# A change to a kernel

A Trainium2 kernel in raw Bass. Each change is traced through the code before it is run; then its result is given, and at the end why.

## The inputs

From the reference program:

~~~python
kernel_name = 'mk_dlrm_tower_d1_rec_r8_1dcc26'
~~~

The reference program's inputs, by name, type and shape:

~~~text
dense_ctx: float32 [512, 16]
ids: int32 [512, 32]
tbl_0: float32 [12500, 256]
tbl_1: float32 [1250, 256]
tbl_2: float32 [12500, 256]
tbl_3: float32 [1000, 256]
tbl_4: float32 [12500, 256]
tbl_5: float32 [1250, 256]
tbl_6: float32 [1250, 256]
tbl_7: float32 [1250, 256]
tbl_8: float32 [1250, 256]
tbl_9: float32 [12500, 256]
tbl_10: float32 [12500, 256]
tbl_11: float32 [1250, 256]
tbl_12: float32 [1000, 256]
tbl_13: float32 [1000, 256]
tbl_14: float32 [1250, 256]
tbl_15: float32 [1250, 256]
tbl_16: float32 [12500, 256]
tbl_17: float32 [12500, 256]
tbl_18: float32 [1250, 256]
tbl_19: float32 [1000, 256]
tbl_20: float32 [12500, 256]
tbl_21: float32 [1250, 256]
tbl_22: float32 [1250, 256]
tbl_23: float32 [1250, 256]
tbl_24: float32 [1000, 256]
tbl_25: float32 [1250, 256]
tbl_26: float32 [1250, 256]
tbl_27: float32 [1250, 256]
tbl_28: float32 [1000, 256]
tbl_29: float32 [1000, 256]
tbl_30: float32 [1000, 256]
tbl_31: float32 [1250, 256]
W_top1: float32 [512, 512]
b_top1: float32 [512]
W_top2: float32 [512, 256]
b_top2: float32 [256]
W_top3: float32 [256, 1]
~~~

## The kernel

This version passes the check below.

~~~python
from contextlib import ExitStack
import concourse.bass as bass
import numpy as np
from concourse import mybir
F32 = mybir.dt.float32
I32 = mybir.dt.int32
ALU = mybir.AluOpType
ACT = mybir.ActivationFunctionType
P = 128
B = 512
F = 32
D = 256
KD = D // P
CTX = 16
H1, H2 = 512, 256
KH1, KH2 = H1 // P, H2 // P
J = P // F
TILES = B // J
PAIRS = TILES // 2
UNIT = 8
UNITS = TILES // UNIT
RING = 16
XT_RING = 8
S = F // 2
Q = 4
MM = S // Q
N = 256
WARM = 16
PARTS = [(UNIT * u, UNIT) for u in range(UNITS - 1)] + [(TILES - 8, 4), (TILES - 4, 4)]
LAST_PART = len(PARTS) - 1
BATCHES = [(0, 64, 8), (64, 64, 17)]
LAST = len(BATCHES) - 1
TURN = [(first + tiles) // 2 + 2 for first, tiles, _ in BATCHES]
CELLS = [(j, q) for j in range(J) for q in range(Q)]
DVE_CELLS, ACT_CELLS = CELLS[:9], CELLS[9:]
LANE = np.arange(F)[:, None]
SLOT = np.arange(S)[None, :]
TAKES_UPPER = np.where(LANE < S, LANE >= SLOT, LANE - S < SLOT)
def part_of(tile):
    return next(i for i, (first, tiles) in enumerate(PARTS) if first <= tile < first + tiles)
def ends_part(p):
    return next((i for i, (first, tiles) in enumerate(PARTS) if 2 * p + 2 == first + tiles), None)
def samples(batch):
    first, tiles, _ = BATCHES[batch]
    return slice(first * J, (first + tiles) * J)
def count(batch):
    return BATCHES[batch][1] * J
def dlrm_tower(nc, table, ids, eye, takes_upper, ctx_t, w1z, w1c, b1, w2, b2, w3, y):
    with ExitStack() as stack:
        def sbuf(name, shape, dt=F32):
            return stack.enter_context(nc.sbuf_tensor(name, shape, dt))
        def psum(name, shape):
            return stack.enter_context(nc.psum_tensor(name, shape, F32))
        def sem(name):
            return stack.enter_context(nc.semaphore(name))
        ids_sb = sbuf("ids_sb", [P, B // J + 1], I32)
        row_number = sbuf("row_number", [P, B // J], I32)
        rows = sbuf("rows", [P, RING, D])
        identity = sbuf("identity", [P, P])
        b1_sb = sbuf("b1_sb", [P, KH1])
        b2_sb = sbuf("b2_sb", [P, KH2])
        w3_sb = sbuf("w3_sb", [P, KH2])
        upper_sb = sbuf("upper_sb", [P, UNIT, S], I32)
        xt = sbuf("xt", [P, XT_RING, 2, KD, P])
        slots = sbuf("slots", [P, 2, UNIT, F])
        z = sbuf("z", [P, MM, B])
        ctx_sb = sbuf("ctx_sb", [CTX, B])
        w1c_sb = sbuf("w1c_sb", [CTX, H1])
        w1z_sb = sbuf("w1z_sb", [P, MM, H1])
        w2_sb = sbuf("w2_sb", [P, KH1, H2])
        h1_sb = sbuf("h1_sb", [P, KH1, N])
        h2_sb = sbuf("h2_sb", [P, KH2, N])
        y_sb = sbuf("y_sb", [1, B])
        xt_ps = [psum(f"xt_ps{i}", [P, 2, KD, P]) for i in range(2)]
        gram_ps = [psum(f"gram_ps{i}", [P, UNIT, J, F]) for i in range(2)]
        mlp_ps = [psum(f"mlp_ps{i}", [P, 2, N]) for i in range(2)]
        ids_loaded = sem("ids_loaded")
        identity_loaded = sem("identity_loaded")
        upper_loaded = sem("upper_loaded")
        ctx_loaded = sem("ctx_loaded")
        w1_loaded = sem("w1_loaded")
        b1_loaded = sem("b1_loaded")
        b2_loaded = sem("b2_loaded")
        w3_loaded = sem("w3_loaded")
        w2_loaded = sem("w2_loaded")
        numbered = sem("numbered")
        rows_landed = [sem(f"rows_landed{i}") for i in range(RING)]
        transposed = sem("pairs_transposed")
        xt_ready = [sem("xt_even_ready"), sem("xt_odd_ready")]
        gram_ready = sem("gram_pairs_ready")
        blocks_ready = sem("blocks_ready")
        slots_ready = sem("slots_ready")
        z_dve = sem("z_dve")
        z_act = sem("z_act")
        h1_done = sem("h1_done")
        h1_ready = sem("h1_ready")
        h2_done = sem("h2_done")
        h2_ready = sem("h2_ready")
        y_done = sem("y_done")
        y_ready = sem("y_ready")
        y_stored = sem("y_stored")
        def h1_ps(batch, n):
            if batch == LAST and n < 2:
                return xt_ps[n][:].rearrange("p i k c -> p (i k c)")[:, 0:count(batch)]
            if batch == LAST:
                return gram_ps[n - 2][:, UNIT // 2:UNIT].rearrange("p g j f -> p (g j f)")[:, 0:count(batch)]
            return mlp_ps[n % 2][:, n // 2, 0:count(batch)]
        def h2_ps(batch, n):
            return mlp_ps[n][:, 0, 0:count(batch)]
        def y_ps(batch):
            return mlp_ps[0][0:1, 1, 0:count(batch)]
        block = stack.enter_context(nc.Block())
        @block.sync
        def _(sp):
            sp.dma_start(ids_sb[:], ids).then_inc(ids_loaded, 16)
            sp.dma_start(identity[:], eye).then_inc(identity_loaded, 16)
            sp.wait_ge(transposed, 1)
            sp.dma_start(upper_sb[:], takes_upper).then_inc(upper_loaded, 16)
            sp.dma_start(ctx_sb[:], ctx_t).then_inc(ctx_loaded, 16)
            sp.dma_start(w1c_sb[:], w1c).then_inc(ctx_loaded, 16)
            sp.dma_start(w1z_sb[:], w1z).then_inc(w1_loaded, 16)
            sp.dma_start(b1_sb[:], b1).then_inc(b1_loaded, 16)
            sp.dma_start(w2_sb[:], w2.rearrange("(k p) n -> p k n", p=P)).then_inc(w2_loaded, 16)
            sp.dma_start(b2_sb[:], b2).then_inc(b2_loaded, 16)
            sp.dma_start(w3_sb[:], w3).then_inc(w3_loaded, 16)
            sp.wait_ge(y_ready, LAST + 1)
            sp.dma_start(y.rearrange("b o -> o b"), y_sb[:]).then_inc(y_stored, 16)
            sp.wait_ge(y_stored, 16)
        @block.gpsimd
        def _(pool):
            pool.wait_ge(numbered, 1)
            for n in range(TILES):
                if n >= RING and n % 2 == 0:
                    pool.wait_ge(transposed, (n - RING) // 2 + 1)
                nc.gpsimd.indirect_dma_start(
                    rows[:, n % RING, :], None, table,
                    bass.IndirectOffsetOnAxis(ap=row_number[:, n:n + 1], axis=0),
                ).then_inc(rows_landed[n % RING], 16)
        def copy_pair(engine, copy, p):
            if p >= XT_RING:
                engine.wait_ge(gram_ready, p - XT_RING + 1)
            engine.wait_ge(transposed, p + 1)
            copy(xt[:, p % XT_RING], xt_ps[p % 2][:]).then_inc(xt_ready[p % 2], 1)
        def take_blocks(engine, copy, quadrants, i):
            first, tiles = PARTS[i]
            engine.wait_ge(gram_ready, (first + tiles) // 2)
            if i >= 2:
                engine.wait_ge(z_dve, i - 1)
                engine.wait_ge(z_act, i - 1)
            for j in quadrants:
                last = copy(slots[F * j:F * j + F, i % 2, 0:tiles, :],
                            gram_ps[i % 2][F * j:F * j + F, 0:tiles, j, :])
            last.then_inc(blocks_ready, 1)
        def spread(engine, copy, cells, done, i):
            first, tiles = PARTS[i]
            engine.wait_ge(slots_ready, i + 1)
            to = z[:].rearrange("p m (g j) -> p m g j", j=J)
            for j, q in cells:
                held = slots[F * j:F * j + F, i % 2, 0:tiles, 0:S].rearrange("p g (m q) -> p m g q", q=Q)
                last = copy(to[F * q:F * q + F, :, first:first + tiles, j], held[:, :, :, q])
            last.then_inc(done, 1)
        @block.vector
        def _(dve):
            def take_upper(i):
                _, tiles = PARTS[i]
                dve.wait_ge(upper_loaded, 16)
                dve.wait_ge(blocks_ready, 2 * (i + 1))
                nc.vector.copy_predicated(slots[:, i % 2, 0:tiles, 0:S], upper_sb[:, 0:tiles, :],
                                          slots[:, i % 2, 0:tiles, S:F]).then_inc(slots_ready, 1)
            def relu2(batch, n):
                dve.wait_ge(b2_loaded, 16)
                dve.wait_ge(h2_done, batch * KH2 + (n + 1))
                nc.vector.tensor_scalar(h2_sb[:, n, 0:count(batch)], h2_ps(batch, n), b2_sb[:, n:n + 1], 0.0,
                                        ALU.add, ALU.max).then_inc(h2_ready, 1)
            def keep_y(batch):
                dve.wait_ge(y_done, batch + 1)
                nc.vector.tensor_copy(y_sb[0:1, samples(batch)], y_ps(batch)).then_inc(y_ready, 1)
            def part(i):
                take_blocks(dve, nc.vector.tensor_copy, (0, 1), i)
                take_upper(i)
                spread(dve, nc.vector.tensor_copy, DVE_CELLS, z_dve, i)
            dve.wait_ge(ids_loaded, 16)
            nc.vector.tensor_tensor(row_number[:], ids_sb[:, 0:B // J],
                                    ids_sb[:, B // J:B // J + 1].broadcast_to([P, B // J]), ALU.add).then_inc(numbered, 1)
            for p in range(PAIRS):
                if p % 2 == 0:
                    copy_pair(dve, nc.vector.tensor_copy, p)
                if p and ends_part(p - 1) is not None:
                    part(ends_part(p - 1))
                for batch in range(LAST):
                    if p == TURN[batch] + 1:
                        for n in range(KH2):
                            relu2(batch, n)
                    if p == TURN[batch] + 2:
                        keep_y(batch)
            part(LAST_PART)
            for n in range(KH2):
                relu2(LAST, n)
            keep_y(LAST)
        @block.scalar
        def _(act):
            def relu1(batch):
                act.wait_ge(b1_loaded, 16)
                for n in range(KH1):
                    act.wait_ge(h1_done, batch * KH1 + (n + 1))
                    nc.scalar.activation(h1_sb[:, n, 0:count(batch)], h1_ps(batch, n), ACT.Relu,
                                         bias=b1_sb[:, n:n + 1]).then_inc(h1_ready, 1)
            def part(i):
                take_blocks(act, nc.scalar.copy, (2, 3), i)
                spread(act, nc.scalar.copy, ACT_CELLS, z_act, i)
            for p in range(PAIRS):
                if p and ends_part(p - 1) is not None:
                    part(ends_part(p - 1))
                if p % 2 == 1:
                    copy_pair(act, nc.scalar.copy, p)
                for batch in range(LAST):
                    if p == TURN[batch]:
                        relu1(batch)
            part(LAST_PART)
            relu1(LAST)
        @block.tensor
        def _(pe):
            def transposes(p):
                if p >= 2:
                    pe.wait_ge(xt_ready[p % 2], p // 2)
                for i in range(2):
                    n = 2 * p + i
                    pe.wait_ge(rows_landed[n % RING], 16 * (n // RING + 1))
                    for k in range(KD):
                        last = nc.tensor.transpose(xt_ps[p % 2][:, i, k, :], rows[:, n % RING, k * P:(k + 1) * P],
                                                   identity[:])
                last.then_inc(transposed, 1)
            def gram(p):
                part = part_of(2 * p)
                first, _ = PARTS[part]
                pe.wait_ge(xt_ready[p % 2], p // 2 + 1)
                if 2 * p == first and part >= 2:
                    pe.wait_ge(blocks_ready, 2 * (part - 1))
                for i in range(2):
                    g = 2 * p + i - first
                    for k in range(KD):
                        x = xt[:, p % XT_RING, i, k, :]
                        last = nc.tensor.matmul(gram_ps[part % 2][:, g].rearrange("p j f -> p (j f)"), x, x,
                                                start=(k == 0), stop=(k == KD - 1))
                last.then_inc(gram_ready, 1)
            def context(batch):
                pe.wait_ge(ctx_loaded, 32)
                if batch == LAST:
                    pe.wait_ge(xt_ready[0], PAIRS // 2)
                    pe.wait_ge(xt_ready[1], PAIRS // 2)
                    pe.wait_ge(blocks_ready, 2 * (LAST_PART - 1))
                if batch:
                    pe.wait_ge(y_ready, batch)
                for n in range(KH1):
                    own_bank = batch == LAST or n < 2
                    nc.tensor.matmul(h1_ps(batch, n), w1c_sb[:, n * P:(n + 1) * P],
                                     ctx_sb[:, samples(batch)], start=own_bank, stop=False, skip_group_check=True)
            def z_complete(batch):
                pe.wait_ge(w1_loaded, 16)
                pe.wait_ge(z_dve, BATCHES[batch][2])
                pe.wait_ge(z_act, BATCHES[batch][2])
            def layer1(batch, n):
                for m in range(MM):
                    done = nc.tensor.matmul(h1_ps(batch, n), w1z_sb[:, m, n * P:(n + 1) * P], z[:, m, samples(batch)],
                                            start=False, stop=(m == MM - 1), skip_group_check=True)
                done.then_inc(h1_done, 1)
            def layer2(batch, n, chunks):
                pe.wait_ge(w2_loaded, 16)
                for k in chunks:
                    pe.wait_ge(h1_ready, batch * KH1 + (k + 1))
                    last = nc.tensor.matmul(h2_ps(batch, n), w2_sb[:, k, n * P:(n + 1) * P],
                                            h1_sb[:, k, 0:count(batch)], start=(k == 0), stop=(k == KH1 - 1))
                    if k == KH1 - 1:
                        last.then_inc(h2_done, 1)
            def layer3(batch):
                pe.wait_ge(w3_loaded, 16)
                for k in range(KH2):
                    pe.wait_ge(h2_ready, batch * KH2 + (k + 1))
                    last = nc.tensor.matmul(y_ps(batch), w3_sb[:, k:k + 1], h2_sb[:, k, 0:count(batch)], start=(k == 0),
                                            stop=(k == KH2 - 1))
                last.then_inc(y_done, 1)
            pe.wait_ge(identity_loaded, 16)
            for p in range(PAIRS):
                transposes(p)
                if p:
                    gram(p - 1)
                for batch in range(LAST):
                    if p == TURN[batch]:
                        context(batch)
                        z_complete(batch)
                        for n in range(KH1):
                            if n >= 2:
                                pe.wait_ge(h1_ready, batch * KH1 + (n - 1))
                            layer1(batch, n)
                    if p == TURN[batch] + 1:
                        pe.wait_ge(h1_ready, batch * KH1 + KH1)
                        for n in range(KH2):
                            layer2(batch, n, range(KH1))
                    if p == TURN[batch] + 2:
                        layer3(batch)
            gram(PAIRS - 1)
            context(LAST)
            for _ in range(WARM):
                nc.tensor.transpose(mlp_ps[1][:, 1, 0:P], identity[:], identity[:])
            z_complete(LAST)
            layer1(LAST, 0)
            for k in range(KH1):
                if k + 1 < KH1:
                    layer1(LAST, k + 1)
                for n in range(KH2):
                    layer2(LAST, n, [k])
            layer3(LAST)
def kernel(**inputs):
    import concourse.bacc as bacc
    from concourse.bass_utils import run_bass_kernel_spmd
    tables = [np.asarray(inputs[f"tbl_{f}"]) for f in range(F)]
    first_row = np.concatenate([[0], np.cumsum([t.shape[0] for t in tables])[:-1]]).astype(np.int32)
    w1 = np.asarray(inputs["W_top1"])
    pair_row = np.zeros((F, F), np.int64)
    pair_row[np.triu_indices(F, k=1)] = np.arange(F * (F - 1) // 2)
    w1z = np.zeros((P, MM, H1), w1.dtype)
    for lane in range(F):
        for slot in range(S):
            other = slot + S * int(TAKES_UPPER[lane, slot])
            if lane != other and not (lane >= S and other == lane - S):
                w1z[F * (slot % Q) + lane, slot // Q] = w1[pair_row[min(lane, other), max(lane, other)]]
    arrays = {
        "table": np.concatenate(tables),
        "ids": np.concatenate([np.asarray(inputs["ids"]).reshape(B // J, P).T, np.tile(first_row, J)[:, None]], axis=1),
        "eye": np.eye(P, dtype=np.float32),
        "takes_upper": np.repeat(np.tile(TAKES_UPPER.astype(np.int32), (J, 1))[:, None, :], UNIT, axis=1),
        "ctx_t": np.ascontiguousarray(np.asarray(inputs["dense_ctx"]).T),
        "w1z": w1z,
        "w1c": np.ascontiguousarray(w1[F * (F - 1) // 2:]),
        "b1": np.ascontiguousarray(np.asarray(inputs["b_top1"]).reshape(KH1, P).T),
        "w2": np.asarray(inputs["W_top2"]),
        "b2": np.ascontiguousarray(np.asarray(inputs["b_top2"]).reshape(KH2, P).T),
        "w3": np.ascontiguousarray(np.asarray(inputs["W_top3"]).reshape(KH2, P).T),
    }
    nc = bacc.Bacc("TRN2", target_bir_lowering=False, num_devices=1)
    drams = [nc.dram_tensor(f"in_{name}", a.shape, mybir.dt.from_np(a.dtype), kind="ExternalInput").ap()
             for name, a in arrays.items()]
    y = nc.dram_tensor("out_y", (B, 1), F32, kind="ExternalOutput").ap()
    dlrm_tower(nc, *drams, y)
    result = run_bass_kernel_spmd(nc, [{f"in_{name}": a for name, a in arrays.items()}], core_ids=[0])
    return result.results[0]["out_y"]
~~~

## The check

Each version is built for the chip and then run in the instruction-level simulator with its race detector on. The run must end, and the outputs must be finite and agree with the reference within bounds. A version can fail by a data race, a semaphore race, a deadlock, NaN or inf, wrong values, a read of memory that it has not written, or a refusal by the build. The simulator fills memory that was never written with NaN and refuses most reads of bytes that still belong to an earlier tile.

## Change 1, to the kernel above

~~~diff
--- before.py
+++ after.py
@@ -25,23 +25,22 @@
 Q = 4
 MM = S // Q
 N = 256
-WARM = 16
-PARTS = [(UNIT * u, UNIT) for u in range(UNITS - 1)] + [(TILES - 8, 4), (TILES - 4, 4)]
-LAST_PART = len(PARTS) - 1
-BATCHES = [(0, 64, 8), (64, 64, 17)]
+WARM = 14
+BATCHES = [(0, 64), (64, 32), (96, 32)]
 LAST = len(BATCHES) - 1
-TURN = [(first + tiles) // 2 + 2 for first, tiles, _ in BATCHES]
+TURN = [(first + tiles) // 2 + 2 for first, tiles in BATCHES]
+LAST_UNIT = UNITS - 1
+LAST_PAIR = PAIRS - 1
 CELLS = [(j, q) for j in range(J) for q in range(Q)]
 DVE_CELLS, ACT_CELLS = CELLS[:9], CELLS[9:]
+LAST_CELLS = [CELLS[:7], CELLS[7:13], CELLS[13:]]
 LANE = np.arange(F)[:, None]
 SLOT = np.arange(S)[None, :]
 TAKES_UPPER = np.where(LANE < S, LANE >= SLOT, LANE - S < SLOT)
-def part_of(tile):
-    return next(i for i, (first, tiles) in enumerate(PARTS) if first <= tile < first + tiles)
-def ends_part(p):
-    return next((i for i, (first, tiles) in enumerate(PARTS) if 2 * p + 2 == first + tiles), None)
+def ended_unit(p):
+    return 2 * p // UNIT if (2 * p + 2) % UNIT == 0 else None
 def samples(batch):
-    first, tiles, _ = BATCHES[batch]
+    first, tiles = BATCHES[batch]
     return slice(first * J, (first + tiles) * J)
 def count(batch):
     return BATCHES[batch][1] * J
@@ -87,11 +86,13 @@
         rows_landed = [sem(f"rows_landed{i}") for i in range(RING)]
         transposed = sem("pairs_transposed")
         xt_ready = [sem("xt_even_ready"), sem("xt_odd_ready")]
+        last_xt_ready = [sem("xt_126_ready"), sem("xt_127_ready")]
         gram_ready = sem("gram_pairs_ready")
         blocks_ready = sem("blocks_ready")
         slots_ready = sem("slots_ready")
         z_dve = sem("z_dve")
         z_act = sem("z_act")
+        z_pool = sem("z_pool")
         h1_done = sem("h1_done")
         h1_ready = sem("h1_ready")
         h2_done = sem("h2_done")
@@ -101,10 +102,12 @@
         y_stored = sem("y_stored")
         def h1_ps(batch, n):
             if batch == LAST and n < 2:
-                return xt_ps[n][:].rearrange("p i k c -> p (i k c)")[:, 0:count(batch)]
+                return xt_ps[n][:, 0, 0, 0:count(batch)]
             if batch == LAST:
-                return gram_ps[n - 2][:, UNIT // 2:UNIT].rearrange("p g j f -> p (g j f)")[:, 0:count(batch)]
+                return gram_ps[0][:, UNIT // 2 * (n - 2)].rearrange("p j f -> p (j f)")[:, 0:count(batch)]
             return mlp_ps[n % 2][:, n // 2, 0:count(batch)]
+        def tile_ps(n):
+            return xt_ps[0][:, 0] if n == TILES - 1 else xt_ps[n // 2 % 2][:, n % 2]
         def h2_ps(batch, n):
             return mlp_ps[n][:, 0, 0:count(batch)]
         def y_ps(batch):
@@ -126,6 +129,13 @@
             sp.wait_ge(y_ready, LAST + 1)
             sp.dma_start(y.rearrange("b o -> o b"), y_sb[:]).then_inc(y_stored, 16)
             sp.wait_ge(y_stored, 16)
+        def spread(engine, copy, cells, done, u):
+            engine.wait_ge(slots_ready, u + 1 if u < LAST_UNIT else u + 2)
+            to = z[:].rearrange("p m (g j) -> p m g j", j=J)
+            for j, q in cells:
+                held = slots[F * j:F * j + F, u % 2, :, 0:S].rearrange("p g (m q) -> p m g q", q=Q)
+                last = copy(to[F * q:F * q + F, :, UNIT * u:UNIT * (u + 1), j], held[:, :, :, q])
+            last.then_inc(done, 1)
         @block.gpsimd
         def _(pool):
             pool.wait_ge(numbered, 1)
@@ -136,37 +146,33 @@
                     rows[:, n % RING, :], None, table,
                     bass.IndirectOffsetOnAxis(ap=row_number[:, n:n + 1], axis=0),
                 ).then_inc(rows_landed[n % RING], 16)
+            spread(pool, nc.gpsimd.tensor_copy, LAST_CELLS[2], z_pool, LAST_UNIT)
         def copy_pair(engine, copy, p):
             if p >= XT_RING:
                 engine.wait_ge(gram_ready, p - XT_RING + 1)
             engine.wait_ge(transposed, p + 1)
             copy(xt[:, p % XT_RING], xt_ps[p % 2][:]).then_inc(xt_ready[p % 2], 1)
-        def take_blocks(engine, copy, quadrants, i):
-            first, tiles = PARTS[i]
-            engine.wait_ge(gram_ready, (first + tiles) // 2)
-            if i >= 2:
-                engine.wait_ge(z_dve, i - 1)
-                engine.wait_ge(z_act, i - 1)
+        def copy_last(engine, copy, i):
+            engine.wait_ge(gram_ready, LAST_PAIR - XT_RING + 1)
+            engine.wait_ge(transposed, LAST_PAIR + 1 + i)
+            copy(xt[:, LAST_PAIR % XT_RING, i], tile_ps(2 * LAST_PAIR + i)).then_inc(last_xt_ready[i], 1)
+        def take_blocks(engine, copy, quadrants, u, tiles, pairs):
+            engine.wait_ge(gram_ready, pairs)
+            if u >= 2:
+                engine.wait_ge(z_dve, u - 1)
+                engine.wait_ge(z_act, u - 1)
             for j in quadrants:
-                last = copy(slots[F * j:F * j + F, i % 2, 0:tiles, :],
-                            gram_ps[i % 2][F * j:F * j + F, 0:tiles, j, :])
+                last = copy(slots[F * j:F * j + F, u % 2, tiles, :],
+                            gram_ps[u % 2][F * j:F * j + F, tiles, j, :])
             last.then_inc(blocks_ready, 1)
-        def spread(engine, copy, cells, done, i):
-            first, tiles = PARTS[i]
-            engine.wait_ge(slots_ready, i + 1)
-            to = z[:].rearrange("p m (g j) -> p m g j", j=J)
-            for j, q in cells:
-                held = slots[F * j:F * j + F, i % 2, 0:tiles, 0:S].rearrange("p g (m q) -> p m g q", q=Q)
-                last = copy(to[F * q:F * q + F, :, first:first + tiles, j], held[:, :, :, q])
-            last.then_inc(done, 1)
+        ALL, FIRST_SIX, LAST_TWO = slice(0, UNIT), slice(0, UNIT - 2), slice(UNIT - 2, UNIT)
         @block.vector
         def _(dve):
-            def take_upper(i):
-                _, tiles = PARTS[i]
+            def take_upper(u, tiles, blocks):
                 dve.wait_ge(upper_loaded, 16)
-                dve.wait_ge(blocks_ready, 2 * (i + 1))
-                nc.vector.copy_predicated(slots[:, i % 2, 0:tiles, 0:S], upper_sb[:, 0:tiles, :],
-                                          slots[:, i % 2, 0:tiles, S:F]).then_inc(slots_ready, 1)
+                dve.wait_ge(blocks_ready, blocks)
+                nc.vector.copy_predicated(slots[:, u % 2, tiles, 0:S], upper_sb[:, tiles, :],
+                                          slots[:, u % 2, tiles, S:F]).then_inc(slots_ready, 1)
             def relu2(batch, n):
                 dve.wait_ge(b2_loaded, 16)
                 dve.wait_ge(h2_done, batch * KH2 + (n + 1))
@@ -175,25 +181,30 @@
             def keep_y(batch):
                 dve.wait_ge(y_done, batch + 1)
                 nc.vector.tensor_copy(y_sb[0:1, samples(batch)], y_ps(batch)).then_inc(y_ready, 1)
-            def part(i):
-                take_blocks(dve, nc.vector.tensor_copy, (0, 1), i)
-                take_upper(i)
-                spread(dve, nc.vector.tensor_copy, DVE_CELLS, z_dve, i)
+            def unit(u):
+                take_blocks(dve, nc.vector.tensor_copy, (0, 1), u, ALL, (UNIT // 2) * (u + 1))
+                take_upper(u, ALL, 2 * (u + 1))
+                spread(dve, nc.vector.tensor_copy, DVE_CELLS, z_dve, u)
             dve.wait_ge(ids_loaded, 16)
             nc.vector.tensor_tensor(row_number[:], ids_sb[:, 0:B // J],
                                     ids_sb[:, B // J:B // J + 1].broadcast_to([P, B // J]), ALU.add).then_inc(numbered, 1)
-            for p in range(PAIRS):
+            for p in range(LAST_PAIR):
                 if p % 2 == 0:
                     copy_pair(dve, nc.vector.tensor_copy, p)
-                if p and ends_part(p - 1) is not None:
-                    part(ends_part(p - 1))
+                if p and ended_unit(p - 1) is not None:
+                    unit(ended_unit(p - 1))
                 for batch in range(LAST):
                     if p == TURN[batch] + 1:
                         for n in range(KH2):
                             relu2(batch, n)
                     if p == TURN[batch] + 2:
                         keep_y(batch)
-            part(LAST_PART)
+            copy_last(dve, nc.vector.tensor_copy, 0)
+            take_blocks(dve, nc.vector.tensor_copy, (0, 1), LAST_UNIT, FIRST_SIX, LAST_PAIR)
+            take_upper(LAST_UNIT, FIRST_SIX, 2 * UNITS)
+            take_blocks(dve, nc.vector.tensor_copy, (0, 1), LAST_UNIT, LAST_TWO, PAIRS)
+            take_upper(LAST_UNIT, LAST_TWO, 2 * UNITS + 2)
+            spread(dve, nc.vector.tensor_copy, LAST_CELLS[0], z_dve, LAST_UNIT)
             for n in range(KH2):
                 relu2(LAST, n)
             keep_y(LAST)
@@ -205,50 +216,64 @@
                     act.wait_ge(h1_done, batch * KH1 + (n + 1))
                     nc.scalar.activation(h1_sb[:, n, 0:count(batch)], h1_ps(batch, n), ACT.Relu,
                                          bias=b1_sb[:, n:n + 1]).then_inc(h1_ready, 1)
-            def part(i):
-                take_blocks(act, nc.scalar.copy, (2, 3), i)
-                spread(act, nc.scalar.copy, ACT_CELLS, z_act, i)
-            for p in range(PAIRS):
-                if p and ends_part(p - 1) is not None:
-                    part(ends_part(p - 1))
+            def unit(u):
+                take_blocks(act, nc.scalar.copy, (2, 3), u, ALL, (UNIT // 2) * (u + 1))
+                spread(act, nc.scalar.copy, ACT_CELLS, z_act, u)
+            for p in range(LAST_PAIR):
+                if p and ended_unit(p - 1) is not None:
+                    unit(ended_unit(p - 1))
                 if p % 2 == 1:
                     copy_pair(act, nc.scalar.copy, p)
                 for batch in range(LAST):
                     if p == TURN[batch]:
                         relu1(batch)
-            part(LAST_PART)
+            take_blocks(act, nc.scalar.copy, (2, 3), LAST_UNIT, FIRST_SIX, LAST_PAIR)
+            copy_last(act, nc.scalar.copy, 1)
+            take_blocks(act, nc.scalar.copy, (2, 3), LAST_UNIT, LAST_TWO, PAIRS)
+            spread(act, nc.scalar.copy, LAST_CELLS[1], z_act, LAST_UNIT)
             relu1(LAST)
         @block.tensor
         def _(pe):
+            def transpose(n):
+                pe.wait_ge(rows_landed[n % RING], 16 * (n // RING + 1))
+                for k in range(KD):
+                    done = nc.tensor.transpose(tile_ps(n)[:, k, :], rows[:, n % RING, k * P:(k + 1) * P], identity[:])
+                return done
             def transposes(p):
                 if p >= 2:
                     pe.wait_ge(xt_ready[p % 2], p // 2)
-                for i in range(2):
-                    n = 2 * p + i
-                    pe.wait_ge(rows_landed[n % RING], 16 * (n // RING + 1))
-                    for k in range(KD):
-                        last = nc.tensor.transpose(xt_ps[p % 2][:, i, k, :], rows[:, n % RING, k * P:(k + 1) * P],
-                                                   identity[:])
-                last.then_inc(transposed, 1)
+                transpose(2 * p)
+                transpose(2 * p + 1).then_inc(transposed, 1)
+            def last_transposes():
+                pe.wait_ge(xt_ready[1], LAST_PAIR // 2)
+                transpose(TILES - 2).then_inc(transposed, 1)
+                pe.wait_ge(xt_ready[0], LAST_PAIR // 2 + 1)
+                transpose(TILES - 1).then_inc(transposed, 1)
+            def product(n):
+                u, g = divmod(n, UNIT)
+                for k in range(KD):
+                    x = xt[:, n // 2 % XT_RING, n % 2, k, :]
+                    done = nc.tensor.matmul(gram_ps[u % 2][:, g].rearrange("p j f -> p (j f)"), x, x,
+                                            start=(k == 0), stop=(k == KD - 1))
+                return done
             def gram(p):
-                part = part_of(2 * p)
-                first, _ = PARTS[part]
+                u = 2 * p // UNIT
                 pe.wait_ge(xt_ready[p % 2], p // 2 + 1)
-                if 2 * p == first and part >= 2:
-                    pe.wait_ge(blocks_ready, 2 * (part - 1))
-                for i in range(2):
-                    g = 2 * p + i - first
-                    for k in range(KD):
-                        x = xt[:, p % XT_RING, i, k, :]
-                        last = nc.tensor.matmul(gram_ps[part % 2][:, g].rearrange("p j f -> p (j f)"), x, x,
-                                                start=(k == 0), stop=(k == KD - 1))
-                last.then_inc(gram_ready, 1)
+                if 2 * p % UNIT == 0 and u >= 2:
+                    pe.wait_ge(blocks_ready, 2 * (u - 1))
+                product(2 * p)
+                product(2 * p + 1).then_inc(gram_ready, 1)
+            def last_gram():
+                pe.wait_ge(last_xt_ready[0], 1)
+                product(TILES - 2)
+                pe.wait_ge(last_xt_ready[1], 1)
+                product(TILES - 1).then_inc(gram_ready, 1)
             def context(batch):
                 pe.wait_ge(ctx_loaded, 32)
                 if batch == LAST:
-                    pe.wait_ge(xt_ready[0], PAIRS // 2)
-                    pe.wait_ge(xt_ready[1], PAIRS // 2)
-                    pe.wait_ge(blocks_ready, 2 * (LAST_PART - 1))
+                    pe.wait_ge(last_xt_ready[0], 1)
+                    pe.wait_ge(last_xt_ready[1], 1)
+                    pe.wait_ge(blocks_ready, 2 * LAST_UNIT)
                 if batch:
                     pe.wait_ge(y_ready, batch)
                 for n in range(KH1):
@@ -256,9 +281,12 @@
                     nc.tensor.matmul(h1_ps(batch, n), w1c_sb[:, n * P:(n + 1) * P],
                                      ctx_sb[:, samples(batch)], start=own_bank, stop=False, skip_group_check=True)
             def z_complete(batch):
+                first, tiles = BATCHES[batch]
                 pe.wait_ge(w1_loaded, 16)
-                pe.wait_ge(z_dve, BATCHES[batch][2])
-                pe.wait_ge(z_act, BATCHES[batch][2])
+                pe.wait_ge(z_dve, (first + tiles) // UNIT)
+                pe.wait_ge(z_act, (first + tiles) // UNIT)
+                if batch == LAST:
+                    pe.wait_ge(z_pool, 1)
             def layer1(batch, n):
                 for m in range(MM):
                     done = nc.tensor.matmul(h1_ps(batch, n), w1z_sb[:, m, n * P:(n + 1) * P], z[:, m, samples(batch)],
@@ -280,7 +308,7 @@
                                             stop=(k == KH2 - 1))
                 last.then_inc(y_done, 1)
             pe.wait_ge(identity_loaded, 16)
-            for p in range(PAIRS):
+            for p in range(LAST_PAIR):
                 transposes(p)
                 if p:
                     gram(p - 1)
@@ -298,7 +326,9 @@
                             layer2(batch, n, range(KH1))
                     if p == TURN[batch] + 2:
                         layer3(batch)
-            gram(PAIRS - 1)
+            gram(LAST_PAIR - 1)
+            last_transposes()
+            last_gram()
             context(LAST)
             for _ in range(WARM):
                 nc.tensor.transpose(mlp_ps[1][:, 1, 0:P], identity[:], identity[:])
~~~

### Trace

1. Hunks in order.
 - Constants: `PARTS` goes, `BATCHES` becomes three batches, and `LAST_UNIT`=15, `LAST_PAIR`=63 and `LAST_CELLS` appear. TURN = [34, 50, 66].
 - New semaphores `last_xt_ready` (two) and `z_pool`.
 - `h1_ps(LAST, n)` moves to 128 columns of xt_ps[0], xt_ps[1], gram_ps[0] tile 0 and gram_ps[0] tile 4. `tile_ps` is new.
 - `spread` is hoisted, and the pool queue gets a spread of three cells.
 - `copy_last` is new. `take_blocks` and `take_upper` take a tile slice and a count.
 - DVE and ACT tails split unit 15 into tiles 0..5 and 6..7.
 - PE gets `transpose`, `last_transposes`, `product` and `last_gram`; `context` and `z_complete` get new counts.

2. PSUM map. xt_ps[i] holds 2·2·128·4 = 2048 bytes, one bank. gram_ps[i] holds 8·128·4 = 4096 bytes, two banks: tiles 0..3 in the first, 4..7 in the second. mlp_ps[i] is one bank. The total is 2+4+2 = 8 banks, unchanged.

3. Main loop, first trips. p=0: `transposes(0)`; DVE copies pair 0 after `transposed`>=1. p=1: ACT copies pair 1, PE runs `gram(0)` on xt_ready[0]>=1. Pool waits on `transposed` reach (126-16)/2+1 = 56 at most, below the 63 counts of the loop. The loop body is equivalent to the old one for units 0..14.

4. Middle: batch 1 at p=50. `z_complete` asks (64+32)/8 = 12 units. Unit 11 ends with pair 47, and DVE and ACT run `unit(11)` at their p=48, after `gram(47)` at PE p=48. `context(1)` waits y_ready>=1, raised at DVE p=36. At p=51 `relu2`, at p=52 `layer3` and `keep_y`, all below 63. No cycle appears. h1 for batch 1 sits at mlp_ps[n%2] half n//2; n<2 starts the bank, n>=2 overwrites on cleared bits. Layer1 at n>=2 waits for the ACT read of the same bank, so that bank stays ordered.

5. Last transposes. `pe.wait_ge(xt_ready[1], LAST_PAIR // 2)` is 31: odd pairs 1..61 number 31, so xt_ps[1] is free. Tile 126 goes to xt_ps[1][:,0]. `xt_ready[0]` >= 32: even pairs 0..62 number 32, so xt_ps[0] is free, and tile 127 goes to xt_ps[0][:,0]. `transposed` goes 63, 64, 65. `copy_last(…, 0)` waits 64 and `copy_last(…, 1)` waits 65. Slot 63%8 = 7 of xt was last read by gram(55), and `gram_ready` >= 56 covers it. The two copies read different banks from each other. The pair of transposes checks out.

6. Does anything order the reads of gram_ps[1] in unit 15 against `last_gram`? DVE's queue:
 `copy_last(dve, nc.vector.tensor_copy, 0)`
 `take_blocks(dve, nc.vector.tensor_copy, (0, 1), LAST_UNIT, FIRST_SIX, LAST_PAIR)`
 The second waits gram_ready>=63 (pairs 0..62 done) and z_dve, z_act>=14. It then reads gram_ps[1] tiles 0..5, partitions 0..31 and 32..63. Tiles 4 and 5 lie in the second bank.
 PE's queue: `pe.wait_ge(last_xt_ready[0], 1)` then `product(TILES - 2)`, which writes gram_ps[1][:, 6] across 128 partitions: the same second bank, all four quadrants.
 PE's wait is met by DVE's copy_last, which comes before the reads. No wait in `last_gram` names blocks_ready; the only one for unit 15 is `blocks_ready` >= 28, for unit 13. So the write of tile 126 and the DVE read of tiles 4..5 are unordered. They are also released by almost the same event: copy_last's completion lets both go, since gram(62) precedes `last_transposes` on PE.

7. Is a different address in one bank harmless? The Trainium skill's PSUM page states that a TensorE write and a VectorE or ScalarE read in one bank and one 32-partition quadrant at the same time raise a collision, disjoint columns included. The quadrants here coincide (0 and 1 for DVE). The old code kept apart from this: its two 4-tile parts used gram_ps[1] and gram_ps[0], and its batch h1 chunks in one mlp bank are guarded by `pe.wait_ge(h1_ready, batch * KH1 + (n - 1))` though their bytes differ. Step 6 therefore stands as a bank conflict.

8. ACT against the same write. ACT reads tiles 0..5, quadrants 2 and 3, before its `copy_last`. `product(TILES - 1)` waits last_xt_ready[1], after that read; `product(TILES - 2)` does not wait for it. A second unordered pair, depending more on timing.

9. Can different increments meet `take_upper(LAST_UNIT, FIRST_SIX, 2 * UNITS)`, i.e. blocks_ready>=32? After unit 14 the value is 30. Earlier units are safe, because ACT's spread waits slots_ready before its next increment. In unit 15 ACT raises blocks_ready twice (tiles 0..5, tiles 6..7) with no slots_ready wait between. ACT's second needs gram_ready 64, hence DVE's copy_last, but not DVE's own first block copies. On paper 30 + two ACT increments makes 32 with DVE's own copies still in flight, and the VectorE page says that same-engine read after write is not safe without a semaphore. Queue order makes this far less likely in time; it is a secondary suspect.

10. Remaining counts. `take_upper(…, 2 * UNITS + 2)` = 34 is the full total. slots_ready reaches 17, matching `u + 2`. z_dve and z_act reach 16, z_pool 1. `context(LAST)` waits blocks_ready>=30, which frees gram_ps[0] after unit 14; last_xt_ready frees both xt_ps banks; y_ready>=2 frees mlp. The four last h1 outputs lie in four different banks, each with its own start.

11. Pool spread: cells (3,1), (3,2), (3,3), SBUF to SBUF, 32 partitions from 96 to 32, 64, 96; shapes [32,4,8] on both sides. No PSUM operand. Whether a Pool copy may shift quadrants the Trainium skill does not say. Its writes are disjoint from the other cells, and PE waits z_pool. The cells 7+6+3 cover all 16.

12. Weighing: values, counts and waits lead to a finite, correct result, and no hang is visible. The first fault is met when PE writes tile 126 into the second bank of gram_ps[1] while DVE reads tiles 4 and 5 there, with both released by the same copy. The blocks_ready ambiguity ranks behind it. The forecast is a data race by PSUM bank conflict.

Verdict before the run: it fails with a data race (chance of passing: 12 in 100).

### Result

The version failed with a data race.

~~~text
PsumBankConflict: PSUM bank conflict (core 0): PE WRITE(gram_ps1) and the earlier DVE READ(gram_ps1) both use PSUM bank 5, partitions 0-31, and nothing orders them: the earlier instruction is DVE instruction #221 and engine PE is only synchronized with DVE instructions through #220.
Prior Instruction I-897 : DVE TensorCopy wait:S[z_act]>=14 out=[dt.float32@slots_set+256:[[512, 32], [1, 192]]] in=[dt.float32@gram_ps1_set:[[1024, 32], [128, 6], [1, 32]]] 
Current Instruction I-2136 :  PE Matmult wait:S[xt_126_ready]>=1 out=[dt.float32@gram_ps1_set+768:[[1024, 128], [1, 128]]] in=[dt.float32@xt_set+3584:[[4096, 128], [1, 128]], dt.float32@xt_set+3584:[[4096, 128], [1, 128]]] start_tensor_calc=True stop_tensor_calc=False tile_size=(128, 128) tile_position=(0, 0) 
~~~

## Trying a fix

Steps 6 and 8: I-897 is DVE #221, reading gram_ps1 tiles 0..5; I-2136 is `product(TILES - 2)` at +768, bank 5. PE knows only #220, `copy_last`. Waiting for `blocks_ready` 32 on PE orders both engines' reads and settles step 9's count.

~~~diff
--- before.py
+++ after.py
@@ -266,4 +266,5 @@
             def last_gram():
                 pe.wait_ge(last_xt_ready[0], 1)
+                pe.wait_ge(blocks_ready, 2 * UNITS)
                 product(TILES - 2)
                 pe.wait_ge(last_xt_ready[1], 1)
~~~

Increments 31 and 32 must be the two first-six copies, since the later ones need `gram_ready` 64, raised after this wait. DVE and ACT need only `gram_ready` 63 and earlier work to reach 32, so no cycle forms. `take_upper` at 32 becomes unambiguous too. The remaining risk is a hidden second fault, such as the quadrant-shifting Pool copies or the final batch's PSUM reuse; the recount of those found none. Chance of passing: 88 in 100.

The patched version passed the check.

The pass confirms that PE's wait for `blocks_ready` 32 orders the two last products behind both engines' reads and brings no deadlock. It cures the fault in the simulator; the patched version was not run on a chip. It gives up the overlap of tile 126's product with the first-six copies. Giving the last two tiles another, freed bank would be another place to mend.

## Why change 1 failed

The deciding rule is on the Trainium skill's PSUM page and in the message: two engines on one bank and 32-partition quadrant must be ordered, whatever the bytes.

In the kernel before the change, part 15 used four tiles of `gram_ps[1]` and part 16 went to `gram_ps[0]`. A chip would be harmed when the two overlap: that page gives an error and wrong data for colliding reads. Not run on a chip.

The trace in hindsight. The forecast was right. Steps 6 and 7 decided it, and both hold.

Step 8's ACT read against the same write is a second pair of the same kind, which the failing run did not reach; the patched version orders it with the same wait, because 32 needs ACT's increment as well. Step 9's doubt stood in the code of the failing version, and its result does not settle it, since the run stopped earlier. The patched version removes the doubt: the second round's increments come only after `gram_ready` 64, which PE raises after it has seen 32. Step 11's Pool copy between quadrants passed the simulator; the chip remains not run.

To carry over. When a change lets one engine read the first tiles of a PSUM buffer while TensorE still writes the later ones, work out which tiles share a bank. Where they share a bank and a 32-partition quadrant, check that the two accesses are ordered: the read waits for the write, or the write waits on an increment that shows the read complete (on that read, or on a later compute instruction or drain of its engine), not on one raised just before it.
